# A change to a kernel

A Trainium2 kernel in raw Bass. Each change is traced through the code before it is run; then its result is given, and at the end why.

## The inputs

From the reference program:

~~~python
kernel_name = 'mk_vit_tower_d4_tok_img256_r4_88068c'
~~~

The reference program's inputs, by name, type and shape:

~~~text
x: float32 [128, 64, 64, 1]
L0_tok_p_w: float32 [32, 3]
L0_tok_p_b: float32 [32]
L0_tok_fw: float32 [4, 2, 32, 32, 12, 12, 2]
L0_tok_w1_w: float32 [4, 32, 32]
L0_tok_w1_b: float32 [4, 32]
L0_tok_w2_w: float32 [4, 32, 32]
L0_tok_w2_b: float32 [4, 32]
L0_tok_q1_w: float32 [4, 32]
L0_tok_q1_b: float32 [4]
L0_tok_q2_w: float32 [1, 4]
L0_tok_q2_b: float32 [1]
L0_attn_q_weight: float32 [64, 64]
L0_ffn_gate_w: float32 [64, 8]
L0_ffn_gate_b: float32 [8]
L0_ffn_w1: float32 [8, 64, 256]
L0_ffn_b1: float32 [8, 256]
L0_ffn_w2: float32 [8, 256, 64]
L0_ffn_b2: float32 [8, 64]
L1_attn_wqv_w: float32 [1536, 64]
L1_attn_wqv_b: float32 [1536]
L1_attn_wk: float32 [8, 64]
L1_attn_fanin_w: float32 [64, 64]
L1_attn_fanin_b: float32 [64]
L1_ffn_router_w: float32 [8, 64]
L1_ffn_w1: float32 [8, 64, 64]
L1_ffn_b1: float32 [8, 64]
L1_ffn_w2: float32 [8, 64, 64]
L1_ffn_b2: float32 [8, 64]
L2_attn_Wqkv: float32 [192, 64]
L2_attn_ln1_g: float32 [64]
L2_attn_ln1_b: float32 [64]
L2_attn_W1: float32 [64, 64]
L2_attn_b1: float32 [64]
L2_attn_W2: float32 [64, 64]
L2_attn_b2: float32 [64]
L2_attn_ln2_g: float32 [64]
L2_attn_ln2_b: float32 [64]
L2_ffn_Wr: float32 [64, 8]
L2_ffn_br: float32 [8]
L2_ffn_W1: float32 [8, 64, 128]
L2_ffn_b1: float32 [8, 128]
L2_ffn_W2: float32 [8, 128, 64]
L2_ffn_b2: float32 [8, 64]
L2_ffn_gamma: float32 [64]
L2_ffn_beta: float32 [64]
L3_attn_w_norm1: float32 [64]
L3_attn_w_qkv: float32 [64, 192]
L3_attn_w_out: float32 [64, 64]
L3_attn_b_out: float32 [64]
L3_attn_w_norm2: float32 [64]
L3_ffn_W_gat: float32 [64, 16]
L3_ffn_att_src: float32 [4, 4]
L3_ffn_att_dst: float32 [4, 4]
L3_ffn_b_gat: float32 [16]
L3_ffn_ln_gamma: float32 [16]
L3_ffn_ln_beta: float32 [16]
L3_ffn_W1: float32 [4, 64, 128]
L3_ffn_b1: float32 [4, 128]
L3_ffn_W2: float32 [4, 128, 64]
L3_ffn_b2: float32 [4, 64]
L3_ffn_edge_index: int32 [2, 262144]
~~~

## The kernel

This version passes the check below. Parts that the changes do not touch are left out, as marked.

~~~python
import numpy as np
from contextlib import ExitStack, contextmanager
import concourse.bass as bass
from concourse import mybir
F32 = mybir.dt.float32
I32 = mybir.dt.int32
BF16 = mybir.dt.bfloat16
ALU = mybir.AluOpType
ACT = mybir.ActivationFunctionType
AX = mybir.AxisListType.X
P = 128
NB = 128
S = 64
D = 64
TILES = NB * S // P
IT = 16
# ... lines 17 to 22 left out
        self.ctx = ctx
        self.bank = [ctx.enter_context(nc.psum_tensor(f"bank{i}", [P, 512], F32)) for i in range(8)]
# ... lines 25 to 29 left out
        self.ident, self.ones, self.upto, self.before, self.iota = c["ident"], c["ones"], c["upto"], c["before"], c["iota"]
        self.falling, self.heads, self.halves, self.own_tile, self.own_half = c["falling"], c["heads"], c["halves"], c["own_tile"], c["own_half"]
        self.of_image, self.same_image, self.pick_row = c["of_image"], c["same_image"], c["pick_row"]
        self.minus_image, self.eight = c["minus_image"], c["eight"]
    def sb(self, name, shape, dt=F32, ctx=None):
        n = self.built[name] = self.built.get(name, 0) + 1
        return (ctx or self.ctx).enter_context(self.nc.sbuf_tensor(name if n == 1 else f"{name}_{n}", list(shape), dt))
# ... lines 37 to 106 left out
    sp = np.zeros((4, KQ, KYG, KX, 2, GI))
# ... lines 108 to 161 left out
def fno_prelude(t, d, f):
# ... lines 163 to 166 left out
    with ExitStack() as ctx:
        sb = lambda name, shape: t.sb("fp_" + name, shape, ctx=ctx)
# ... lines 169 to 176 left out
        with t.stage("even_in", "odd_in", "small_in", "fold_done", "fold_turned", "s_done", "s_moved", "b_sum", "qb_done", "own", "even_kept", "odd_kept", "proj_kept", "proj_ready") as \
                (block, even_in, odd_in, small_in, fold_done, fold_turned, s_done, s_moved, b_sum, qb_done, own, even_kept, odd_kept, proj_kept, proj_ready):
            raw_in, kept = (even_in, odd_in), (even_kept, odd_kept)
# ... lines 180 to 248 left out
        sb = lambda name, shape: t.sb("f_" + name, shape, ctx=ctx)
# ... lines 250 to 260 left out
def fno(t, d, ranks):
# ... lines 262 to 268 left out
    with ExitStack() as ctx:
# ... lines 270 to 272 left out
        sb = lambda name, shape, dt=F32: t.sb("f_" + name, shape, dt, ctx=ctx)
# ... lines 274 to 296 left out
        with t.stage(*names) as (block, g_loaded, x0_done, x0_moved, x1_done, x1_moved, lift_done, lift_moved, q0_done, q0_moved,
# ... lines 298 to 379 left out
            def _(p):
                for k in range(SEND_STEPS):
                    p.wait_ge(placed, k // PART_STEPS + 1)
                    p.wait_ge(rows_in[k // PART_STEPS % 2], 16 * (k // PART_STEPS // 2 + 1))
                    p.wait_ge(y_done, send_at(k) + 1)
                    ranks.send(p, k, 0, STEP_COLS // 2, sent[k % HD_SENDS])
                    p.wait_ge(y_done, send_at(k) + 4)
                    ranks.send(p, k, STEP_COLS // 2, STEP_COLS, sent[k % HD_SENDS])
                for j in range(HD_SENDS):
                    p.wait_ge(sent[j], 16 * STEP_COLS * SEND_STEPS // HD_SENDS)
                p.sem_inc(scattered, 1)
            @block.tensor
            def _(pe):
# ... lines 393 to 422 left out
                def mix(u, half):
                    gi, l = u // LAYERS, u % LAYERS
                    for k4 in range(KX // 4):
# ... lines 426 to 434 left out
                        for j in range(4):
                            kx = k4 * 4 + j
                            for r in range(2):
                                for kg in range(KYG):
                                    for q in range(2):
# ... lines 440 to 443 left out
                                        lo = (1 - r) * CH
# ... lines 445 to 550 left out
            def _(act):
# ... lines 552 to 612 left out
                def in_modes(u, ch):
                    for b in range(4):
# ... lines 615 to 617 left out
                        act.activation(dst, t.bank[6 + b % 2][:, 0:288].rearrange("p (k m b) -> p k m b", k=KYG, b=2), ACT.Copy).then_inc(e_moved, 1)
                def head(gi):
                    act.wait_ge(q_added, CHUNKS * LAYERS * (gi + 1))
                    for hf in range(2):
                        act.activation(qa[:, hf, :], qa[:, hf, :], ACT.Relu, bias=f.qb[:, 0:1]).then_inc(relu_done, 1)
                    for n in range(2):
                        act.wait_ge(o_done, 2 * gi + n + 1)
                        act.activation(hq[:, n * 8:(n + 1) * 8, :], t.bank[n][:, :].rearrange("p (k d) -> p k d", d=D), ACT.Identity, bias=const["q2_b_rep"][:, 0:1]).then_inc(o_moved, 1)
# ... lines 626 to 646 left out
            def _(v):
                c = Chain(v, own)
                def rank_part(n):
# ... lines 650 to 659 left out
                    lo, hi = rank_items(n)
# ... lines 661 to 720 left out
        def _(act):
            if centre:
                act.wait_ge(centred, 1)
            act.activation(tmp, base, ACT.Square).then_inc(squared, 1)
            act.wait_ge(var_ready, 1)
            act.activation(var, var, ACT.Sqrt).then_inc(std_ready, 1)
def turn_stage(t, src, dst):
    nc = t.nc
    with t.stage("turned", "moved") as (block, turned, moved):
        G = src.shape[1] // GT
        @block.tensor
        def _(pe):
            for g in range(G):
                if g >= 2:
                    pe.wait_ge(moved, g - 1)
                for k in range(GT):
                    last = pe.transpose(t.bank[g % 2][0:D, k * P:(k + 1) * P], src[:, g * GT + k, :], t.ident[:, :])
                last.then_inc(turned, 1)
        @block.scalar
        def _(act):
            for g in range(G):
                act.wait_ge(turned, g + 1)
                act.activation(dst[0:D, g * 512:(g + 1) * 512], t.bank[g % 2][0:D, :], ACT.Copy).then_inc(moved, 1)
def l0_attention(t, q_w):
    nc = t.nc
    with ExitStack() as ctx:
# ... lines 747 to 752 left out
            def _(v):
                v.memset(att[:], 0.0)
        with nc.Fori(0, STEPS) as it:
# ... lines 756 to 758 left out
            with t.stage("q_done", "q_moved", "s_done", "a_ready", "v_done", "h_added") as (block, q_done, q_moved, s_done, a_ready, v_done, h_added):
                @block.tensor
                def _(pe):
                    def values(g):
                        pe.wait_ge(a_ready, g + 1)
                        if g >= 2:
                            pe.wait_ge(h_added, g - 1)
# ... lines 766 to 768 left out
                    for g in range(G):
                        if g >= 2:
                            pe.wait_ge(q_moved, g - 1)
                        pe.matmul(t.bank[g % 2][0:D, :], q_w, xt[0:D, g * 512:(g + 1) * 512], start=True, stop=True).then_inc(q_done, 1)
# ... lines 773 to 783 left out
                def _(act):
                    for g in range(G):
                        if g >= 2:
                            act.wait_ge(v_done, g - 1)
                        act.wait_ge(s_done, g + 1)
                        for hf in range(2):
                            r = slice(hf * S, hf * S + S)
                            sc = t.bank[2 + g % 2][r, :].rearrange("p (k c) -> p k c", c=P)[:, :, r]
                            last = act.activation(att[r, g % 2, :, r], sc, ACT.Sigmoid)
                        last.then_inc(a_ready, 1)
                @block.vector
                def _(v):
                    def add(g):
                        v.wait_ge(v_done, g + 1)
                        hg = t.h[:, bass.ds(it * IT + g * GT, GT), :]
                        v.tensor_tensor(hg, hg, t.bank[4 + g % 2][:, 0:GT * D].rearrange("p (k d) -> p k d", d=D), ALU.add).then_inc(h_added, 1)
                    for g in range(G):
                        v.wait_ge(q_done, g + 1)
# ... lines 802 to 857 left out
class TopTwoGate:
    def __init__(self, t, ctx, gw):
        self.t, self.gw = t, gw
        self.b = GateBuffers(t, ctx, "e1", TILES, 8)
# ... lines 862 to 888 left out
class ImageGate:
# ... lines 890 to 907 left out
    def vector(self, v, c, bank, l_done, gates):
# ... lines 909 to 916 left out
        load, over = b.p1[:, 0, :], b.p2[:, 0, :]
        c.link(v.tensor_scalar(load, t.bank[3][:, 0:8], float(S), None, ALU.mult))
        c.link(v.tensor_scalar(over, load, self.cap, None, ALU.is_gt))
# ... lines 920 to 922 left out
        c.link(v.tensor_tensor(load, load, over, ALU.mult))
# ... lines 924 to 977 left out
def experts(t, name, make_gate, E, F, act_fn, w1, b1, w2, b2, pick, base, finish, gain=None, shift=None, beside=None):
# ... lines 979 to 984 left out
    with ExitStack() as ctx:
        sb = lambda n, shape: t.sb(f"{name}_{n}", shape, ctx=ctx)
# ... lines 987 to 999 left out
        h_bank, g_bank, y_bank, o_bank, l_bank = t.bank[0:4], t.bank[4:6], t.bank[6], t.bank[7], t.bank[2]
        gate_sems = [n for n in ("shifted", "exped", "picked", "counted", "mean_ready", "logit_done", "shares", "load_done", "apart", "spread_ready", "g_done")]
# ... lines 1002 to 1020 stand in the diff
            def _(pe):
                def turn_in(j):
# ... lines 1023 to 1064 left out
                def seconds(p):
                    g, v = p // pairs, p % pairs
                    if v == 0:
                        if g >= 1:
                            pe.wait_ge(y_moved, g)
                        pe.matmul(y_bank[0:D, :], b2[0:E, :], gate_t[0:E, g % 2, :], start=True, stop=False, skip_group_check=True)
                    pe.wait_ge(gated, 2 * p + 2)
                    for j in range(2):
                        n = 2 * p + j
                        half = slice(j * D, j * D + D)
                        pe.matmul(y_bank[half, :], w2[:, 2 * v + j, :], hid[:, n % HR, :], start=(j == 1 and v == 0), stop=(v == pairs - 1), skip_group_check=True).then_inc(y_done, 1)
# ... lines 1076 to 1112 left out
            def _(act):
# ... lines 1114 to 1122 left out
                for i in range(CK):
                    squares(i)
                    root(i)
                    for j in range(4 * i, 4 * i + 4):
                        act.wait_ge(xt_turned, j + 1)
                        act.activation(xt[:, j * 512:(j + 1) * 512], t.bank[j % 2][:, :], ACT.Copy).then_inc(xt_moved, 1)
                gate.scalar(act)
                def turned_gates(g):
# ... lines 1131 to 1133 left out
                    act.activation(gate_t[:, g % 2, :], o_bank[:, :], ACT.Copy).then_inc(gt_moved, 1)
                def move_out(g):
# ... lines 1136 to 1138 left out
                    act.activation(yt[:, g % 2, :], y_bank[:, :], ACT.Copy).then_inc(y_moved, 1)
                turned_gates(0)
                for n in range(GS * units):
# ... lines 1142 to 1151 left out
                    act.activation(hid[:, n % HR, :], h_bank[n % 4][:, :], act_fn, bias=b1[:, s:s + 1]).then_inc(u_moved, 1)
# ... lines 1153 to 1161 left out
            def _(v):
                c = Chain(v, own)
                def norm_in(i):
                    hi = t.h[:, i * IT:(i + 1) * IT, :]
                    c.link(v.tensor_reduce(mean[:], hi, AX, ALU.add))
# ... lines 1167 to 1171 left out
                    v.tensor_tensor(x[:, :, 0, :], hi, bc(mean[:], D), ALU.add).then_inc(centred, 1)
# ... lines 1173 to 1199 left out
                def add_out(i):
                    hi = t.h[:, i * IT:(i + 1) * IT, :]
                    c.link(v.tensor_tensor(hi, hi, acc[:, i * IT:(i + 1) * IT, :], ALU.add))
                def guard_out(i):
                    hi = t.h[:, i * IT:(i + 1) * IT, :]
                    ai, lo, to = acc[:, i * IT:(i + 1) * IT, :], x[:, :, 0, :], sq[:]
                    big = 3.4028234663852886e38
                    c.link(v.tensor_scalar(to, ai, 0.0, 1e4, ALU.is_gt, ALU.mult))
                    c.link(v.tensor_scalar(lo, ai, 0.0, -1e4, ALU.is_lt, ALU.mult))
# ... lines 1209 to 1222 left out
                def norm_out_c(i):
                    hi, ai = t.h[:, i * IT:(i + 1) * IT, :], acc[:, i * IT:(i + 1) * IT, :]
# ... lines 1225 to 1258 left out
def dense_stage(t, src_t, w, dst, width, base=None, K=D + 1):
    per = 512 // width if width > D else GT
    IT = dst.shape[1]
    with t.stage("m_done", "m_moved") as (block, m_done, m_moved):
        @block.tensor
        def _(pe):
            for g in range(IT // per):
                if g >= 2:
                    pe.wait_ge(m_moved, g - 1)
                for k in range(per):
                    n = g * per + k
                    last = pe.matmul(t.bank[g % 2][:, k * width:(k + 1) * width], src_t[0:K, n * P:(n + 1) * P], w, start=True, stop=True)
                last.then_inc(m_done, 1)
        @block.vector
        def _(v):
            for g in range(IT // per):
                v.wait_ge(m_done, g + 1)
                b = t.bank[g % 2][:, 0:per * width].rearrange("p (k d) -> p k d", d=width)
                if base is None:
                    v.tensor_copy(dst[:, g * per:(g + 1) * per, :], b).then_inc(m_moved, 1)
                else:
                    v.tensor_tensor(dst[:, g * per:(g + 1) * per, :], b, base[:, g * per:(g + 1) * per, :], ALU.add).then_inc(m_moved, 1)
# ... lines 1281 to 1328 left out
            def _(act):
                for n in range(2 * G):
                    act.wait_ge(low_done, n + 1)
                    if n >= 2:
                        act.wait_ge(e_used, n - 1)
                    act.activation(sbuf(n, ex), sbuf(n, low), ACT.Exp).then_inc(ex_done, 1)
# ... lines 1335 to 1385 left out
        def _(pe):
            for g in range(G):
                if g >= 2:
                    pe.wait_ge(m_moved, g - 1)
                pe.matmul(t.bank[g % 2][0:D, :], w, xt[0:D + 1, g * 512:(g + 1) * 512], start=True, stop=True).then_inc(m_done, 1)
        @block.scalar
        def _(act):
            for g in range(G):
                act.wait_ge(m_done, g + 1)
                act.activation(dst[0:D, g * 512:(g + 1) * 512], t.bank[g % 2][0:D, :], func).then_inc(m_moved, 1)
# ... lines 1396 to 1404 left out
        def _(v):
            v.memset(xt[D:D + 1, :], 1.0)
            v.memset(qt[D:D + 1, :], 1.0)
            v.memset(va[:, :, D:D + 1], 1.0)
    return x, y, z, xt, qt, va
def l2_attention(t, wq, wkv, g1, b1, w1, w2, g2, b2):
    nc = t.nc
    with ExitStack() as ctx:
        x, y, z, xt, qt, va = attention_buffers(t, ctx, "a2")
        with nc.Fori(0, STEPS) as it:
# ... lines 1415 to 1421 left out
            act_dense_stage(t, xt, w1, qt, ACT.Gelu)
# ... lines 1423 to 1428 left out
        def _(v):
            v.tensor_tensor(out, a, b, ALU.add)
def l3_attention(t, n1, wq, wkv, wo, n2):
    nc = t.nc
    with ExitStack() as ctx:
        x, y, z, xt, qt, va = attention_buffers(t, ctx, "a3")
        with nc.Fori(0, STEPS) as it:
# ... lines 1436 to 1439 left out
            linear_attention(t, xt, wq, wkv, qt, y, va, z)
            turn_stage(t, z, xt)
# ... lines 1442 to 1452 stand in the diff
        sb = lambda name, shape: t.sb("a1_" + name, shape, ctx=ctx)
        x = sb("x", [P, GP, 2, D])
# ... lines 1455 to 1460 left out
        wsum = sb("wsum", [D + 1, NH])
        ks = sb("k", [P, 2, NH, S])
# ... lines 1463 to 1468 stand in the diff
        at = sb("at", [P, 2, 4, P])
        ot = sb("ot", [P, 2, GP, S])
        sg = sb("sg", [P, GP, S])
        y = sb("y", [P, GP, S])
        sums, den_b, turn_b, q_b, any_b, out_b = t.bank[0:2], t.bank[2], t.bank[3], t.bank[4:6], t.bank[6], t.bank[7]
# ... lines 1474 to 1480 stand in the diff
            def _(v):
                v.memset(xt[D:D + 1, :, :, :], 1.0)
# ... lines 1483 to 1493 stand in the diff
            @block.vector
            def _(v):
# ... lines 1496 to 1516 left out
                def gated(g):
                    v.wait_ge(sg_done, g + 1)
                    if g >= 1:
                        v.wait_ge(fan_done, g)
                    v.tensor_tensor(y[:], ot[:, g % 2], sg[:], ALU.mult).then_inc(y_ready, 1)
                def add(g):
                    v.wait_ge(fan_done, g + 1)
                    hg = t.h[:, g * GP:(g + 1) * GP, :]
                    v.tensor_tensor(hg, hg, any_b[:, :].rearrange("p (k d) -> p k d", d=D), ALU.add).then_inc(h_added, 1)
                c.link(v.tensor_reduce(wsum[:], wq.rearrange("p (h w) -> p h w", w=D), AX, ALU.add))
                v.tensor_scalar(wsum[:], wsum[:], -1.0, None, ALU.mult).then_inc(wsum_ready, 1)
                centre(0)
                variance(0)
# ... lines 1530 to 1540 stand in the diff
                        g, r = k // GP, k % GP
                        if g + 1 < GROUPS and r == 3 and i == 2:
                            centre(g + 1)
                        if g + 1 < GROUPS and r == 3 and i == 7:
                            variance(g + 1)
                        if g + 1 < GROUPS and r == 3 and i == 13:
# ... lines 1547 to 1553 stand in the diff
            @block.scalar
            def _(act):
                def turned_in(g, j):
                    act.wait_ge(xt_turned, 2 * g + j + 1)
                    if g >= 2:
                        act.wait_ge(out_done, GP * (g - 1))
                    b = any_b[:, :].rearrange("p (k m q i) -> p k m q i", k=4, m=2, q=Q4)
                    now = slice(4 * j, 4 * j + 4)
                    act.activation(xt[0:D, g % 2, now, :], any_b[0:D, :].rearrange("p (k s) -> p k s", k=4), ACT.Copy)
                    for m in range(2):
                        act.activation(xq[0:D, g % 2, now].rearrange("p k (q m i) -> p m k q i", q=Q4, m=2)[:, m], b[0:D, :, m], ACT.Copy)
                    for m in range(2):
                        r = slice(m * D, (m + 1) * D)
                        last = act.activation(xk[r, g % 2, now, :], any_b[r, :].rearrange("p (k m s) -> p m k s", k=4, m=2)[:, m], ACT.Copy)
                    last.then_inc(xt_moved, 1)
                def keys(k):
                    act.wait_ge(xt_moved, k // 4 + 1)
                    if k >= 2:
                        act.wait_ge(sum_done, I16 * (k - 1))
# ... lines 1573 to 1578 stand in the diff
                def root(g):
                    act.wait_ge(var_ready, g + 1)
                    act.activation(var[:], var[:], ACT.Sqrt).then_inc(std_ready, 1)
                def exp1(k):
                    act.wait_ge(sum_done, I16 * (k + 1))
                    act.activation(ex[:], sums[k % 2][:, :], ACT.Exp, scale=-0.125).then_inc(ex_done, 1)
                def log(k):
                    act.wait_ge(den_done, k + 1)
                    act.activation(ln[:], den_b[:, :], ACT.Ln, bias=1.0).then_inc(ln_done, 1)
                def exp2(k):
                    act.wait_ge(add_done, k + 1)
                    if k >= 2:
                        act.wait_ge(out_done, k - 1)
                    act.activation(a[:, k % 2].rearrange("p h s -> p (h s)"), sums[k % 2][:, :], ACT.Exp, scale=-0.125).then_inc(a_done, 1)
                def values(k):
                    act.wait_ge(vf_done, k + 1)
                    if k >= 2:
                        act.wait_ge(out_done, k - 1)
                    for m in range(2):
                        last = act.activation(vf[:, k % 2, :, m, :], any_b[:, :].rearrange("p (h w) -> p h w", w=D), ACT.Copy, scale=t.of_image[:, m:m + 1])
                    last.then_inc(vf_moved, 1)
                def backs(k):
                    act.wait_ge(vb_done, k + 1)
                    act.activation(vb[:, k % 2].rearrange("p m c w -> p (m c w)"), any_b[:, :], ACT.Copy).then_inc(vb_moved, 1)
                def move(k):
                    act.wait_ge(turn_done, k + 1)
                    if k >= 2:
                        act.wait_ge(out_done, k - 1)
                    for m in range(2):
                        last = act.activation(at[:, k % 2, :, m * S:(m + 1) * S].rearrange("p c (q i) -> p c q i", q=Q4),
                                              turn_b[:, :].rearrange("p (c q m i) -> p m c q i", q=Q4, m=2, i=I16)[:, m], ACT.Copy)
                    last.then_inc(at_moved, 1)
                def outs(k):
                    act.wait_ge(out_done, k + 1)
                    if k >= 2 * GP and k % GP == 0:
                        act.wait_ge(y_ready, k // GP - 1)
                    act.activation(ot[:, k // GP % 2, k % GP, :], out_b[:, k % 2 * S:k % 2 * S + S], ACT.Copy).then_inc(o_moved, 1)
                def gate(g):
                    act.wait_ge(o_moved, GP * (g + 1))
                    if g >= 1:
                        act.wait_ge(y_ready, g)
                    act.activation(sg[:], ot[:, g % 2], ACT.Sigmoid, scale=1.702).then_inc(sg_done, 1)
                squares(0)
                root(0)
# ... lines 1623 to 1653 stand in the diff
                free = [None]
                def take_any(then):
                    if free[0] is not None:
# ... lines 1657 to 1661 left out
                    for n in range(4):
                        last = pe.transpose(any_b[:, n * P:(n + 1) * P], x[:, 4 * j + n].rearrange("p a d -> p (a d)"), t.ident[:, :])
                    last.then_inc(xt_turned, 1)
# ... lines 1665 to 1671 stand in the diff
                    last.then_inc(q_done, 1)
                def offsets(k):
                    pe.wait_ge(ks_done, k + 1)
                    if k >= 2:
                        pe.wait_ge(a_done, k - 1)
# ... lines 1677 to 1686 stand in the diff
                    if k >= 1:
                        pe.wait_ge(ln_done, k)
                    pe.matmul(den_b[:, :], t.same_image[:, :], ex[:], start=True, stop=True).then_inc(den_done, 1)
                def add_log(k):
                    pe.wait_ge(ln_done, k + 1)
                    pe.matmul(sums[k % 2][:, :], t.eight[:, :], ln[:], start=False, stop=True, skip_group_check=True).then_inc(add_done, 1)
                def values(k):
                    pe.wait_ge(xt_moved, k // 4 + 1)
                    take_any((vf_moved, k + 1))
                    pe.matmul(any_b[:, :], xq[:, k // GP % 2, k % GP, :], wvf, start=True, stop=True).then_inc(vf_done, 1)
                def backs(k):
                    take_any((vb_moved, k + 1))
# ... lines 1699 to 1701 left out
                    last.then_inc(vb_done, 1)
                def turn(k):
                    pe.wait_ge(a_done, k + 1)
                    if k >= 1:
                        pe.wait_ge(at_moved, k)
                    for n in range(4):
                        last = pe.transpose(turn_b[:, n * P:(n + 1) * P], a[:, k % 2, 2 * n:2 * n + 2, :].rearrange("p e s -> p (e s)"), t.ident[:, :])
                    last.then_inc(turn_done, 1)
                def out(k):
                    pe.wait_ge(at_moved, k + 1)
                    pe.wait_ge(vf_moved, k + 1)
                    pe.wait_ge(vb_moved, k + 1)
                    if k >= 2:
                        pe.wait_ge(o_moved, k - 1)
                    dst = out_b[:, k % 2 * S:k % 2 * S + S]
                    for e in range(NH):
                        pe.matmul(dst, vf[:, k % 2, e].rearrange("p m w -> p (m w)"), a[:, k % 2, e, :], start=(e == 0), stop=False, skip_group_check=True)
                    for n in range(4):
                        for m in range(2):
                            last = pe.matmul(dst[m * D:(m + 1) * D, :], vb[:, k % 2, m, n, :], at[:, k % 2, n, m * S:(m + 1) * S], start=False, stop=(n == 3), skip_group_check=True)
                    last.then_inc(out_done, 1)
                def fan_in(g):
                    pe.wait_ge(y_ready, g + 1)
                    take_any((h_added, g + 1))
# ... lines 1726 to 1729 left out
                    last.then_inc(fan_done, 1)
# ... lines 1731 to 1734 left out
                for k in range(TILES + 1):
                    g, r = k // GP, k % GP
                    for i in range(I16):
# ... lines 1738 to 1763 left out
LISTED = EDGES + NODES
COLS = LISTED // P
RUN = 64
CHUNKS_E = LISTED // (P * RUN)
ROWS = LISTED // RUN
HD, EX = 4, 4
# ... lines 1770 to 1774 left out
class Scatter:
# ... lines 1776 to 1779 left out
    def fetch(self, sp, step, loaded):
        sp.dma_start(self.idx[:], self.place[:, bass.ds(step * self.n, self.n)]).then_inc(loaded, 16)
        sp.dma_start(self.rows[:], self.edges[:, bass.ds(step * self.n, self.n), :]).then_inc(loaded, 16)
    def fetch_all(self, sp, loaded):
        sp.dma_start(self.idx[:], self.place).then_inc(loaded, 16)
        sp.dma_start(self.rows[:], self.edges).then_inc(loaded, 16)
        sp.wait_ge(loaded, 32)
    def send_some(self, p, first, count, sent):
        for k in range(first, first + count):
            p.indirect_dma_start(out=self.dst, out_offset=bass.IndirectOffsetOnAxis(ap=self.idx[:, k:k + 1], axis=0),
                                 in_=self.rows[:, k, :], in_offset=None).then_inc(sent, 16)
    def send(self, p, sent):
        for k in range(self.n):
            p.indirect_dma_start(out=self.dst, out_offset=bass.IndirectOffsetOnAxis(ap=self.idx[:, k:k + 1], axis=0),
                                 in_=self.rows[:, k, :], in_offset=None).then_inc(sent, 16)
        p.wait_ge(sent, 16 * self.n)
PARTS = 4
QC = COLS // PARTS
# ... lines 1798 to 1807 left out
def rank_items(n):
# ... lines 1809 to 1817 left out
    lo = start + sum(per[m % 4] for m in range(origin, n))
    return min(lo, end), min(lo + per[n % 4], end)
class EdgeRank:
    def __init__(self, t, ctx, d):
        sb = lambda name, shape, dt=F32: t.sb("r_" + name, shape, dt, ctx=ctx)
# ... lines 1823 to 1828 left out
        self.key = sb("key", [P, COLS], BF16)
# ... lines 1830 to 1856 left out
    def send(self, p, k, lo, hi, sent):
        for j in range(lo, hi):
            at = k % PART_STEPS * STEP_COLS + j
            p.indirect_dma_start(out=self.dst, out_offset=bass.IndirectOffsetOnAxis(ap=self.pos[:, k // PART_STEPS, at:at + 1], axis=0),
                                 in_=self.rows[:, k // PART_STEPS % 2, at, :], in_offset=None).then_inc(sent, 16)
def clamp_edges(t, d, rank):
    with ExitStack() as ctx:
        sb = lambda name, shape, dt=F32: t.sb("s_" + name, shape, dt, ctx=ctx)
        edges = sb("edges", [P, COLS, 2], I32)
        node, source, mask = [sb(k, [P, COLS]) for k in ("node", "source", "mask")]
        low = sb("low", [P, COLS], I32)
        minus = sb("minus", [1, 2], I32)
        with t.stage("f_loaded", "own", "clamped", "sent") as (block, loaded, own, clamped, sent):
            @block.sync
            def _(sp):
                sp.dma_start(edges[:], d["edges"]).then_inc(loaded, 16)
                sp.wait_ge(clamped, 1)
                sp.dma_start(d["listed"], edges[:]).then_inc(sent, 16)
                sp.dma_start(d["sorted2"][0:1, :], minus[:]).then_inc(sent, 16)
                sp.wait_ge(sent, 32)
            @block.vector
            def _(v):
# ... lines 1879 to 1881 left out
                v.wait_ge(loaded, 16)
# ... lines 1883 to 1895 left out
def find_starts(t, d, start):
    with ExitStack() as ctx:
        where = t.sb("s_where", [P, TILES], I32, ctx=ctx)
        with t.stage("pool_sent", "f_loaded", "sent") as (block, gathered, loaded, sent):
            @block.gpsimd
            def _(p):
                p.wait_ge(loaded, 16)
                for k in range(TILES):
                    p.indirect_dma_start(out=start[:, 0, k:k + 1], out_offset=None, in_=d["place2"],
                                         in_offset=bass.IndirectOffsetOnAxis(ap=where[:, k:k + 1], axis=0)).then_inc(gathered, 16)
                p.wait_ge(gathered, 16 * TILES)
            @block.sync
            def _(sp):
                sp.dma_start(where[:], d["place1"][0:NODES].rearrange("(k p) -> p k", p=P), allow_slow_non_contiguous=True).then_inc(loaded, 16)
                sp.wait_ge(gathered, 16 * TILES)
                sp.dma_start(d["starts"][0:NODES].rearrange("(k p) -> p k", p=P), start[:, 0, :], allow_slow_non_contiguous=True).then_inc(sent, 16)
                sp.wait_ge(sent, 16)
                sp.dma_start(start[:, 1, :], d["starts"][1:NODES + 1].rearrange("(k p) -> p k", p=P), allow_slow_non_contiguous=True).then_inc(sent, 16)
                sp.wait_ge(sent, 32)
def graph_attention(t, d, start, wg, att_src, att_dst, b_gat, gamma, beta, scores):
    nc = t.nc
    NEG = -1e30
    with ExitStack() as outer:
        tails = t.sb("g_tails", [P, CHUNKS_E, 3, 20], ctx=outer)
        with ExitStack() as ctx:
# ... lines 1921 to 1928 left out
                def _(v):
                    c = Chain(v, own)
                    c.link(v.tensor_copy(tab_w[:, 0:16], wg))
                    for n, a in enumerate((att_src, att_dst)):
                        c.link(v.tensor_tensor(prod[:], wg, a, ALU.mult))
                        c.link(v.tensor_reduce(tab_w[:, 16 + HD * n:16 + HD * (n + 1)], prod[:].rearrange("p (h e) -> p h e", e=EX), AX, ALU.add))
            with nc.Fori(0, STEPS) as it:
# ... lines 1936 to 1938 left out
                with t.stage("sent") as (block, sent):
                    @block.sync
                    def _(sp):
                        sp.dma_start(d["table"].rearrange("(i k p) f -> i p k f", p=P, k=IT)[bass.ds(it, 1)].squeeze(0), tab[:]).then_inc(sent, 16)
                        sp.wait_ge(sent, 16)
# ... lines 1944 to 1963 left out
            def chunk(fetched, now):
                with t.stage("f_loaded", "own", "staged", "pool_gathered", "em", "ee_ready", "st_ready", "sent") as (block, loaded, own, staged, gathered, em, ee_ready, st_ready, sent):
# ... lines 1966 to 1968 left out
                        def _(p):
                            p.wait_ge(staged, 1)
                            p.indirect_dma_start(out=g0[:, k_in, :], out_offset=None, in_=d["table"], in_offset=bass.IndirectOffsetOnAxis(ap=first[:, k_in:k_in + 1], axis=0)).then_inc(gathered, 16)
                            for j in range(RUN):
                                p.indirect_dma_start(out=g[:, k_in, j, :], out_offset=None, in_=d["table"], in_offset=bass.IndirectOffsetOnAxis(ap=idx[:, k_in, j:j + 1], axis=0)).then_inc(gathered, 16)
                            p.wait_ge(gathered, 16 * (RUN + 1))
                    @block.sync
                    def _(sp):
                        if fetched is not None:
                            for dst, off in ((es, 1), (ep, 0)):
                                src = flat2[off:off + LISTED, :].rearrange("(c p j) w -> c p j w", p=P, j=RUN)[bass.ds(c_in, 1)].squeeze(0)
                                sp.dma_start(dst[:, k_in], src).then_inc(loaded, 16)
                            sp.wait_ge(loaded, 32)
                        if now is not None:
                            sp.wait_ge(st_ready, 1)
                            sp.dma_start(d["states"].rearrange("(c p j) f -> c p (j f)", p=P, j=RUN)[bass.ds(now[0], 1)].squeeze(0), st[:].rearrange("p j h f -> p (j h f)")).then_inc(sent, 16)
                            sp.wait_ge(sent, 16)
                    @block.vector
                    def _(v):
                        c = Chain(v, own)
                        if fetched is not None:
                            v.wait_ge(loaded, 32)
# ... lines 1991 to 2014 left out
                        kept = keep[:].unsqueeze(1).broadcast_to([P, HD, RUN])
# ... lines 2016 to 2039 left out
                        def _(act):
                            act.wait_ge(em, 1)
                            act.activation(r[:], r[:], ACT.Exp).then_inc(ee_ready, 1)
                            act.activation(e[:], e[:], ACT.Exp).then_inc(ee_ready, 1)
# ... lines 2044 to 2048 left out
        with ExitStack() as ctx:
# ... lines 2050 to 2058 left out
                def _(pe):
                    for n in range(CHUNKS_E):
                        if n >= 2:
                            pe.wait_ge(moved, n - 1)
                        for k in range(3):
                            last = pe.transpose(t.bank[n % 2][0:20, k * P:(k + 1) * P], tails[:, n, k, :], t.ident[:, :])
                        last.then_inc(turned, 1)
                @block.vector
                def _(v):
                    for n in range(CHUNKS_E):
                        v.wait_ge(turned, n + 1)
                        v.tensor_copy(line[:, :, n * P:(n + 1) * P], t.bank[n % 2][0:20, 0:3 * P].rearrange("p (k r) -> p k r", r=P)).then_inc(moved, 1)
# ... lines 2071 to 2087 left out
                def _(act):
                    act.wait_ge(diffs, 1)
                    act.activation(ww[:], ww[:], ACT.Exp).then_inc(exped, 1)
                    act.activation(line[:, 1, :], line[:, 1, :], ACT.Exp).then_inc(exped, 1)
            with t.stage("turned", "moved", "own", "sent") as (block, turned, moved, own, sent):
                @block.tensor
                def _(pe):
                    for n in range(CHUNKS_E):
                        if n >= 2:
                            pe.wait_ge(moved, n - 1)
                        for k in range(2):
                            last = pe.transpose(t.bank[n % 2][:, k * 20:(k + 1) * 20], back[:, k, n * P:(n + 1) * P], t.ident[0:20, 0:20])
                        last.then_inc(turned, 1)
# ... lines 2101 to 2113 left out
                def _(sp):
                    sp.wait_ge(own, 2)
                    dst = d["carries"][1:ROWS + 1, :].rearrange("(c p) f -> p c f", p=P)
                    sp.dma_start(dst, co[:].rearrange("p c h f -> p c (h f)")).then_inc(sent, 16)
                    sp.dma_start(d["carries"][0:1, :], ww[0:1, 0:ST]).then_inc(sent, 16)
                    sp.wait_ge(sent, 32)
# ... lines 2120 to 2135 left out
                def _(p):
                    p.wait_ge(staged, 1)
                    for k in range(TILES):
                        p.indirect_dma_start(out=se[:, k].rearrange("p h f -> p (h f)"), out_offset=None, in_=d["states"], in_offset=bass.IndirectOffsetOnAxis(ap=end[:, k:k + 1], axis=0)).then_inc(gathered, 16)
                        p.indirect_dma_start(out=sc[:, k].rearrange("p h f -> p (h f)"), out_offset=None, in_=d["carries"], in_offset=bass.IndirectOffsetOnAxis(ap=row[:, 1, k:k + 1], axis=0)).then_inc(gathered, 16)
                    p.wait_ge(gathered, 32 * TILES)
                @block.scalar
                def _(act):
                    act.wait_ge(diffs, 1)
                    act.activation(wa[:], wa[:], ACT.Exp).then_inc(exped, 1)
                    act.activation(wb[:], wb[:], ACT.Exp).then_inc(exped, 1)
                    act.wait_ge(var_ready, 1)
                    act.activation(s2[:], s2[:], ACT.Sqrt).then_inc(std_ready, 1)
# ... lines 2149 to 2196 left out
def shape_constants():
# ... lines 2198 to 2208 left out
    c["own_tile"] = row[:, None] // 2 == np.arange(TILES)
    c["own_half"] = row[:, None] % 2 == row // S
    image, query, from_image = (row // 16) % 2, row % 16, row // 64
# ... lines 2212 to 2218 stand in the diff
def rows(v):
    return np.tile(v[None], (P, 1))
def with_bias(w, b):
    return np.concatenate([w, b[None]], 0)
def experts_in(w1):
    E, _, F = w1.shape
# ... lines 2225 to 2227 left out
def experts_out(w2):
    E, F, _ = w2.shape
    return w2.reshape(E * F // P, P, D).transpose(1, 0, 2)
def tower_layout(inp):
    w = {}
    w["a0_q"] = inp["L0_attn_q_weight"]
    for key, pre, gate in (("e0", "L0_ffn_", None), ("e1", "L1_ffn_", None)):
# ... lines 2235 to 2247 left out
    w["pick_pairs"] = np.concatenate([two, rest(two), two, rest(two)], 0)
    w["e0_gate"], w["e0_gate_b"] = inp["L0_ffn_gate_w"], rows(inp["L0_ffn_gate_b"])
    w["e1_gate"] = inp["L1_ffn_router_w"].T
# ... lines 2251 to 2273 left out
def edge_layout(edge_index):
    loops = np.arange(NODES, dtype=edge_index.dtype)
    listed = np.concatenate([np.stack([loops, loops]), edge_index], 1)
    return np.ascontiguousarray(listed.T).reshape(P, COLS, 2)
def load_stage(t, pairs):
    with t.stage("f_loaded") as (block, loaded):
        @block.sync
        def _(sp):
            for dst, src in pairs:
                sp.dma_start(dst[:], src).then_inc(loaded, 16)
            sp.wait_ge(loaded, 16 * len(pairs))
def vit_tower(nc, const, fno_in, weights, edges, out):
    with ExitStack() as ctx:
# ... lines 2287 to 2292 left out
        for name, shape, dt in (("listed", [P, COLS, 2], I32), ("sorted1", [LISTED, 2], I32), ("sorted2", [LISTED + 1, 2], I32),
# ... lines 2294 to 2309 left out
        l0_attention(t, w["a0_q"][:])
        with ExitStack() as side:
# ... lines 2312 to 2321 stand in the diff
        graph_attention(t, d, start, w["gat_w"][:], w["gat_src"][:], w["gat_dst"][:], w["gat_b_gat"][:], w["gat_ln_gamma"][:], w["gat_ln_beta"][:], scores)
        experts(t, "e3", lambda ctx: ScoreGate(t, ctx, scores[:]), 4, 128, ACT.Gelu, w["e3_w1"], w["e3_b1"], w["e3_w2"], w["e3_b2"], w["pick_half"], None, "add")
        with t.stage("sent") as (block, sent):
            @block.sync
            def _(sp):
                sp.dma_start(out, t.h[:]).then_inc(sent, 16)
                sp.wait_ge(sent, 16)
# ... lines 2329 to 2349 left out
~~~

## The check

Each version is built for the chip and then run in the instruction-level simulator with its race detector on. The run must end, and the outputs must be finite and agree with the reference within bounds. A version can fail by a data race, a semaphore race, a deadlock, NaN or inf, wrong values, a read of memory that it has not written, or a refusal by the build. The simulator fills memory that was never written with NaN and refuses most reads of bytes that still belong to an earlier tile.

## Change 1, to the kernel above

~~~diff
--- before.py
+++ after.py
@@ -1002,19 +1002,22 @@
         with t.stage(*names, *gate_sems, "f_loaded", "pool_first0", "pool_first1") as (block, own, centred, squared, var_ready, std_ready, x_ready, xt_turned, xt_moved, l_done, each_ready,
                                              gt_turned, gt_moved, u_done, u_moved, g_spread, gated, y_done, y_moved, o_done, o_used, *_, loaded, sent0, sent1):
             if beside is not None:
-                @block.sync
-                def _(sp):
-                    beside.fetch_all(sp, loaded)
+                scatter, first_send, sends = beside
+                if first_send == 0:
+                    @block.sync
+                    def _(sp):
+                        scatter.fetch_all(sp, loaded)
                 @block.gpsimd
                 def _(p):
-                    p.wait_ge(loaded, 32)
-                    rounds = FIRST_SENDS // STEP_SENDS
+                    if first_send == 0:
+                        p.wait_ge(loaded, 32)
+                    rounds = sends // STEP_SENDS
                     for n in range(rounds):
                         if n < 2 * GS:
                             p.wait_ge(xt_moved, n // 2 + 1)
                         else:
                             p.wait_ge(y_done, (n - 2 * GS) * GS * units // (rounds - 2 * GS) + 1)
-                        beside.send_some(p, n * STEP_SENDS, STEP_SENDS, (sent0, sent1)[n % 2])
+                        scatter.send_some(p, first_send + n * STEP_SENDS, STEP_SENDS, (sent0, sent1)[n % 2])
                     p.wait_ge(sent0, 16 * STEP_SENDS * (rounds // 2))
                     p.wait_ge(sent1, 16 * STEP_SENDS * (rounds // 2))
             @block.tensor
@@ -1442,11 +1445,14 @@
             dense_stage(t, xt, wo, z[:], D, base=x[:])
             norm_stage(t, z[:], x[:], 1e-6, centre=False, gain=n2, add_src=True)
             add_stage(t, h, h, x[:])
-TILE_SENDS = 28
-FIRST_SENDS = 320
+TILE_SENDS = 25
+FIRST_SENDS = 352
+ACT_SLOTS = 2
 STEP_SENDS = 4
 def l1_attention(t, wq, wk, wvf, wvb, fan, fan_b, by_row):
     nc, NH, Q4, I16, RD, GP = t.nc, 8, 4, 16, 3, 8
+    V16 = I16 - ACT_SLOTS
+    step_of = lambda n: n // V16 * I16 + n % V16
     GROUPS = TILES // GP
     SENDS = 8
     with ExitStack() as ctx:
@@ -1463,6 +1469,8 @@
         vf = sb("vf", [P, 2, NH, 2, D])
         vb = sb("vb", [P, 2, 2, 4, D])
         top = sb("top", [P, RD, Q4, NH * S])
+        over = sb("over", [P, ACT_SLOTS, Q4, NH, S])
+        qs = sb("qs", [P, 2, ACT_SLOTS, NH * Q4])
         ex = sb("ex", [P, 512])
         ln = sb("ln", [P, 512])
         a = sb("a", [P, 2, NH, S])
@@ -1474,7 +1482,7 @@
         own_xt = lambda k, m: xt[:, k // GP % 2, k % GP, m * S:(m + 1) * S]
         names = ["own", "centred", "squared", "var_ready", "std_ready", "x_ready", "xt_turned", "xt_moved",
                  "wsum_ready", "ks_done", "q_done", "top_done", "sum_done", "ex_done", "den_done", "ln_done", "add_done", "a_done",
-                 "turn_done", "at_moved", "vf_done", "vf_moved", "vb_done", "vb_moved", "out_done", "o_moved", "sg_done", "y_ready", "fan_done", "h_added"]
+                 "turn_done", "at_moved", "vf_done", "vf_moved", "vb_done", "vb_moved", "out_done", "o_moved", "sg_done", "y_ready", "fan_done", "h_added", "over_done", "qs_ready"]
         names += [f"pool_row{n}" for n in range(SENDS)]
         with t.stage("z") as (block, z):
             @block.vector
@@ -1483,11 +1491,11 @@
                 v.memset(xq[D:D + 1, :, :, :], 1.0)
         with t.stage(*names) as (block, own, centred, squared, var_ready, std_ready, x_ready, xt_turned, xt_moved,
                                  wsum_ready, ks_done, q_done, top_done, sum_done, ex_done, den_done, ln_done, add_done, a_done,
-                                 turn_done, at_moved, vf_done, vf_moved, vb_done, vb_moved, out_done, o_moved, sg_done, y_ready, fan_done, h_added, *sent):
+                                 turn_done, at_moved, vf_done, vf_moved, vb_done, vb_moved, out_done, o_moved, sg_done, y_ready, fan_done, h_added, over_done, qs_ready, *sent):
             @block.gpsimd
             def _(p):
                 for k in range(TILES):
-                    p.wait_ge(top_done, I16 * k + 1)
+                    p.wait_ge(top_done, V16 * k + 1)
                     by_row.send_some(p, FIRST_SENDS + k * TILE_SENDS, TILE_SENDS, sent[k % SENDS])
                 for one in sent:
                     p.wait_ge(one, 16 * TILE_SENDS * TILES // SENDS)
@@ -1530,11 +1538,11 @@
                 scaled(0)
                 for k in range(TILES):
                     v.wait_ge(ks_done, k + 1)
-                    v.wait_ge(q_done, k + 1)
-                    for i in range(I16):
-                        n = k * I16 + i
+                    v.wait_ge(qs_ready, k + 1)
+                    for i in range(V16):
+                        n = k * V16 + i
                         if n >= RD:
-                            v.wait_ge(sum_done, n - RD + 1)
+                            v.wait_ge(sum_done, step_of(n - RD) + 1)
                         q = q_b[k % 2][:, :].rearrange("p (h q i) -> p i q h", h=NH, q=Q4)[:, i].unsqueeze(3).broadcast_to([P, Q4, NH, S])
                         kk = ks[:, k % 2].unsqueeze(1).broadcast_to([P, Q4, NH, S])
                         v.tensor_tensor(top[:, n % RD].rearrange("p q (h s) -> p q h s", s=S), q, kk, ALU.max).then_inc(top_done, 1)
@@ -1547,7 +1555,7 @@
                             scaled(g + 1)
                         if g >= 1 and r == 1 and i == 4:
                             gated(g - 1)
-                        if g >= 1 and r == 1 and i == 14:
+                        if g >= 1 and r == 1 and i == 13:
                             add(g - 1)
                 gated(GROUPS - 1)
                 add(GROUPS - 1)
@@ -1573,6 +1581,22 @@
                     for e in range(NH):
                         last = act.activation(ks[:, k % 2, e, :], xk[:, k // GP % 2, k % GP, :], ACT.Copy, scale=wk[:, e:e + 1])
                     last.then_inc(ks_done, 1)
+                def over_keys(k, part):
+                    slot, q = part // Q4, part % Q4
+                    if part == 0:
+                        act.wait_ge(qs_ready, k + 1)
+                        act.wait_ge(ks_done, k + 1)
+                    if q == 0 and k >= 1:
+                        act.wait_ge(sum_done, I16 * (k - 1) + V16 + slot + 1)
+                    for e in range(NH):
+                        at_q = e * Q4 + q
+                        last = act.activation(over[:, slot, q, e, :], ks[:, k % 2, e, :], ACT.Relu, scale=-1.0, bias=qs[:, k % 2, slot, at_q:at_q + 1])
+                    if q == Q4 - 1:
+                        last.then_inc(over_done, 1)
+                def hold(k):
+                    act.wait_ge(q_done, k + 1)
+                    held = q_b[k % 2][:, :].rearrange("p (n i) -> p i n", i=I16)[:, V16:I16, :]
+                    act.activation(qs[:, k % 2], held, ACT.Copy).then_inc(qs_ready, 1)
                 def squares(g):
                     act.wait_ge(centred, g + 1)
                     act.activation(sq[:], x[:, :, 0, :], ACT.Square).then_inc(squared, 1)
@@ -1623,31 +1647,45 @@
                 turned_in(0, 0)
                 keys(0)
                 turned_in(0, 1)
+                hold(0)
+                def over_some(k, lo, hi):
+                    if k < TILES:
+                        for part in range(lo, hi):
+                            over_keys(k, part)
                 for k in range(TILES + 1):
                     g, r = k // GP, k % GP
                     if k >= 1:
                         exp1(k - 1)
+                    over_some(k, 0, 1)
+                    if k >= 1:
                         log(k - 1)
+                    over_some(k, 1, 2)
                     if g >= 1 and r == 1:
                         gate(g - 1)
                     if k >= 1:
                         exp2(k - 1)
                     if g + 1 < GROUPS and r == 3:
                         squares(g + 1)
+                    over_some(k, 2, 4)
                     if k < TILES:
                         values(k)
                     if g + 1 < GROUPS and r == 3:
                         root(g + 1)
                     if k >= 1:
                         move(k - 1)
+                    over_some(k, 4, 5)
                     if k < TILES:
                         backs(k)
                     if k + 1 < TILES:
                         keys(k + 1)
+                    over_some(k, 5, 6)
                     if k >= 1:
                         outs(k - 1)
+                    over_some(k, 6, 8)
                     if g + 1 < GROUPS and 5 <= r < 7:
                         turned_in(g + 1, r - 5)
+                    if k + 1 < TILES:
+                        hold(k + 1)
                 gate(GROUPS - 1)
             @block.tensor
             def _(pe):
@@ -1665,7 +1703,8 @@
                 def queries(k):
                     pe.wait_ge(xt_moved, k // 4 + 1)
                     if k >= 2:
-                        pe.wait_ge(top_done, I16 * (k - 1))
+                        pe.wait_ge(top_done, V16 * (k - 1))
+                        pe.wait_ge(over_done, ACT_SLOTS * (k - 1))
                     for e in range(NH):
                         for m in range(2):
                             last = pe.matmul(q_b[k % 2][m * D:(m + 1) * D, e * S:(e + 1) * S], wq[:, e * D:(e + 1) * D], own_xt(k, m), start=True, stop=True)
@@ -1677,10 +1716,14 @@
                     pe.matmul(sums[k % 2][:, :], t.minus_image[:, :], ks[:, k % 2].rearrange("p h s -> p (h s)"), start=True, stop=False, skip_group_check=True)
                     pe.matmul(sums[k % 2][:, :], xq[:, k // GP % 2, k % GP, :], wsum[:].unsqueeze(2).broadcast_to([D + 1, NH, S]), start=False, stop=False, skip_group_check=True)
                 def step(k, i):
-                    n = k * I16 + i
-                    pe.wait_ge(top_done, n + 1)
+                    n = k * V16 + i
+                    if i < V16:
+                        pe.wait_ge(top_done, n + 1)
+                    else:
+                        pe.wait_ge(over_done, ACT_SLOTS * k + i - V16 + 1)
                     for q in range(Q4):
-                        last = pe.matmul(sums[k % 2][32 * q:32 * q + 32, :], t.pick_row[:, i, :], top[:, n % RD, q, :], start=False, stop=(i == I16 - 1), skip_group_check=True)
+                        rhs = top[:, n % RD, q, :] if i < V16 else over[:, i - V16, q].rearrange("p h s -> p (h s)")
+                        last = pe.matmul(sums[k % 2][32 * q:32 * q + 32, :], t.pick_row[:, i, :], rhs, start=False, stop=(i == I16 - 1), skip_group_check=True)
                     last.then_inc(sum_done, 1)
                 def den(k):
                     pe.wait_ge(ex_done, k + 1)
@@ -2212,7 +2255,7 @@
     c["of_image"] = image[:, None] == np.arange(2)
     c["same_image"] = image[:, None] == image
     col = np.arange(32)
-    c["minus_image"] = -1.0 * (from_image[:, None] == image[None, :])
+    c["minus_image"] = np.where(query < 16 - ACT_SLOTS, -1.0, 1.0)[None, :] * (from_image[:, None] == image[None, :])
     c["eight"] = 8.0 * np.eye(P)
     c["pick_row"] = 2.0 * ((from_image[:, None, None] == (col // 16)[None, None]) & (np.arange(16)[None, :, None] == (col % 16)[None, None]))
     return {k: np.ascontiguousarray(v.astype(f32)) for k, v in c.items()}
@@ -2312,10 +2355,11 @@
             by_row = Scatter(t, side, "by_row", COLS, d["place2"].rearrange("(p c) w -> p (c w)", p=P),
                              d["sorted1"].rearrange("(p c) w -> p c w", p=P), d["sorted2"])
             experts(t, "e0", lambda ctx: TopOneGate(t, ctx, w["e0_gate"][:], w["e0_gate_b"][:]), 8, 256, ACT.Relu, w["e0_w1"], w["e0_b1"], w["e0_w2"], w["e0_b2"], w["pick"], None, "guard",
-                    beside=by_row)
+                    beside=(by_row, 0, FIRST_SENDS))
             l1_attention(t, w["a1_q"][:], w["a1_k"][:], w["a1_vf"][:], w["a1_vb"][:], w["a1_out"][:], w["a1_out_b"][:], by_row)
-        find_starts(t, d, start)
-        experts(t, "e1", lambda ctx: TopTwoGate(t, ctx, w["e1_gate"][:]), 8, 64, ACT.Gelu, w["e1_w1"], w["e1_b1"], w["e1_w2"], w["e1_b2"], w["pick_pairs"], "kept", "add")
+            find_starts(t, d, start)
+            experts(t, "e1", lambda ctx: TopTwoGate(t, ctx, w["e1_gate"][:]), 8, 64, ACT.Gelu, w["e1_w1"], w["e1_b1"], w["e1_w2"], w["e1_b2"], w["pick_pairs"], "kept", "add",
+                    beside=(by_row, FIRST_SENDS + TILES * TILE_SENDS, COLS - FIRST_SENDS - TILES * TILE_SENDS))
         l2_attention(t, w["a2_q"][:], w["a2_kv"][:], w["a2_ln1_g"][:], w["a2_ln1_b"][:], w["a2_w1"][:], w["a2_w2"][:], w["a2_ln2_g"][:], w["a2_ln2_b"][:])
         experts(t, "e2", lambda ctx: ImageGate(t, ctx, w["e2_gate"][:]), 8, 128, ACT.Gelu, w["e2_w1"], w["e2_b1"], w["e2_w2"], w["e2_b2"], w["pick_half"], "own", "norm", w["e2_gamma"][:], w["e2_beta"][:])
         l3_attention(t, w["a3_norm1"][:], w["a3_q"][:], w["a3_kv"][:], w["a3_out"][:], w["a3_norm2"][:])
~~~

### Trace

1. Diff in order.
   - `experts`: `beside` becomes a triple `(scatter, first_send, sends)`. The load and its wait are conditional, and `rounds` comes from `sends`.
   - Constants: `TILE_SENDS` 25, `FIRST_SENDS` 352, `ACT_SLOTS` 2, with `V16` = 14 and `step_of`.
   - New SBUF `over` and `qs`; new semaphores `over_done` and `qs_ready`.
   - The gpsimd wait is rescaled to `V16`. The vector loop is cut to 14 steps and waits on `qs_ready`; `add` moves from i 14 to 13.
   - Scalar gains `over_keys`, `hold` and the interleaved `over_some`.
   - Tensor: `queries` gets an extra wait, and `step` chooses between `top` and `over`.
   - `minus_image` changes sign for queries 14 and 15.
   - `find_starts` and e1 move inside `side`, and e1 gets `beside`.

2. Do the sends cover every column once? The old total is 320 + 64·28 = 2112, which would be `COLS`. It now divides as 352 in e0, 64·25 = 1600 in l1, and 2112 − 1952 = 160 in e1, starting at 1952. Both 352 and 160 divide by 4, giving 88 and 40 rounds. Both are even, so `16 * STEP_SENDS * (rounds // 2)` is 2816 and 1280 on each semaphore, exact. In l1 each semaphore gets 8 tiles · 25 · 16 = 3200, equal to `16 * TILE_SENDS * TILES // SENDS`. The ranges meet with no gap or overlap.

3. Can the gpsimd waits in e1 be met? With 512-column groups, GS is 16. Rounds 0 to 31 wait for `xt_moved` 1 to 16, and CK·4 = 16 increments exist. Rounds 32 to 39 wait for `y_done` of (n−32)·GS·units//8 + 1; the last is 7/8 of the total plus 1, below GS·units. Nothing divides by zero since 40 > 32. In e0 the divisor is 56 and the last wait is 55/56 of the total plus 1, also reachable.

4. Is the index data alive and loaded in e1? `scatter.fetch_all` ran in e0's stage, and l1 already sends from those buffers in a later stage without reloading. `side` now encloses e1, so the buffers are not released. The removed wait on `loaded` belongs only to the unloaded branch. `find_starts` reads `place1` and `place2`; the sends write `sorted2`, so moving 160 sends after it takes nothing from it. The printed consumer that follows the sort is `graph_attention`, after e1.

5. Is the arithmetic the same? A vector step gives max(q,k); `pick_row` weights it 2, `wsum` brings −q and `minus_image` −k: 2max − q − k. An offloaded step gives Relu(−k + q) = max(q,k) − k, doubled to 2max − 2k. The wanted result then needs +k. `np.where(query < 16 - ACT_SLOTS, -1.0, 1.0)[None, :]` puts +1 on output columns 14 and 15 of each sixteen. The matmul's stationary columns are the output partitions, whose `query` is row % 16, the same i that `pick_row` selects. The sign is on the right axis.

6. Is the layout right? `queries` writes head e at columns e·64, so a column is e·64 + q·16 + i. `"p (n i) -> p i n"` with i = 16 gives n = 4e + q; slicing 14:16 leaves [128, 2, 32], matching `qs[:, k % 2]`. The bias index `e * Q4 + q` is that n. `over[:, slot, q, e, :]` is flattened as `(h s)`, the order of `top`. All 4·8 pieces of a slot are written before its increment at part 3 or 7, and both slots are written at k = 0 before PE reads them. Bias is a [P,1] SBUF operand and scale an immediate, legal for ScalarE, which may also read PSUM.

7. Could ACT's `hold` collide with VectorE on `q_b`? Vector now waits for `qs_ready` ≥ k+1 before its first read of bank k%2, so it starts after ACT's read completes. `hold(k+1)` reads the other bank. `hold(k+2)` follows `q_done`, whose writer `queries(k+2)` waits `V16 * (k + 1)`, all vector reads of tile k. The PSUM collision that the Trainium skill describes for two engines in one bank and quadrant is kept apart.

8. Slot reuse. Vector n = 13 waits step_of(10)+1 = 11. n = 14 (tile 1, i 0) waits step_of(11)+1 = 12; n = 17 waits step_of(14)+1 = 17, because tile 0 has sixteen sums. The last, n = 895, waits step_of(892)+1 = 1008+10+1 = 1022, the step that read that slot. `over` slot 0 at k = 1 waits 0+14+1 = 15, tile 0's step 14; slot 1 waits 16. Both are exact. `ks` bank reuse: `keys(k)` waits sums of tile k−2, which follow both its tops and its overs. `qs` reuse after two tiles is read and written by in-order ScalarE, with the PE waits on `over_done` between them. New reads after writes on ScalarE carry waits: `qs_ready` and `ks_done` at part 0.

9. Deadlock at the start? ACT runs `keys(0)`, `turned_in(0, 1)`, `hold(0)`. `hold(0)` needs `queries(0)`, which waits `xt_moved` ≥ 1 from earlier ACT work. `over_some(0, …)` then needs only finished items, interleaved with `values(0)` and `backs(0)`. No ring appears in the printed lines.

10. Deadlock in a middle tile? PE `step(k, 14)` needs over parts 0 to 3, behind `exp1`, `log` and `exp2` of k−1. `step(k, 15)` needs part 7, behind `values(k)`, `move(k-1)`, `backs(k)` and `outs(k-1)`. So PE must issue `out(k-1)` before step 15 of tile k. The placement inside `for i in range(I16)` is left out; no claim is made about it. `turned_in` and `hold(k+1)` come after part 7, so they do not delay it. `hold(k+1)` needs `queries(k+1)`, whose `over_done` wait is `ACT_SLOTS * k`, tile k−1's, already past.

11. Does moving `add(g-1)` to i = 13 hold up PE? Vector stops there for `fan_done`, having issued all 14 tops of the tile. PE's steps 14 and 15 now use `over`, not vector, so PE can reach `fan_in` even if late in the tile. `gated` at i = 4 precedes it. The i = 13 `scaled` call still falls inside `range(V16)`.

12. Last tile and space. At k = 64 `over_some` and `hold` are skipped, and `exp1(63)` waits 1024 sums, all produced. l1 grows by 16384 + 512 bytes per partition, while e1 carries about 25 KB of scatter buffers, as e0 did. A full total cannot be formed.

13. Forecast: a pass. The riskiest new access is ACT's `hold` on a `q_b` bank shared with VectorE; `v.wait_ge(qs_ready, k + 1)` closes it. The remaining risks are the unseen PE position of `out(k-1)`, which could deadlock, and SBUF space.

Verdict before the run: it passes the check (chance of passing: 81 in 100).

### Result

The version passed the check. It also gave the right result on a Trainium2 chip.

## Why change 1 passed

A near version failed with a data race:

~~~text
PsumBankConflict: PSUM bank conflict (core 0): Activation READ(bank4) and the earlier DVE READ(bank4) both use PSUM bank 4, partitions 0-31, and nothing orders them: the earlier instruction is DVE instruction #4342 and engine Activation is only synchronized with DVE instructions through #4337.
Prior Instruction I-54308 : DVE TensorTensor out=[dt.float32@a1_top_set+4096:[[6144, 128], [1, 2048]]] in=[dt.float32@bank4_set+2:[[512, 128], [16, 4], [64, 8], [0, 64]], dt.float32@a1_k_set:[[1024, 128], [0, 4], [1, 512]]] op=AluOpType.max  update:S[top_done]++1
[cut]
~~~

From that version to this one:

~~~diff
--- before.py
+++ after.py
@@ -1539,5 +1539,5 @@
                 for k in range(TILES):
                     v.wait_ge(ks_done, k + 1)
-                    v.wait_ge(q_done, k + 1)
+                    v.wait_ge(qs_ready, k + 1)
                     for i in range(V16):
                         n = k * V16 + i
@@ -1585,9 +1585,6 @@
                     slot, q = part // Q4, part % Q4
                     if part == 0:
-                        act.wait_ge(q_done, k + 1)
+                        act.wait_ge(qs_ready, k + 1)
                         act.wait_ge(ks_done, k + 1)
-                        held = q_b[k % 2][:, :].rearrange("p (n i) -> p i n", i=I16)[:, V16:I16, :]
-                        act.activation(qs[:, k % 2], held, ACT.Copy).then_inc(qs_ready, 1)
-                        act.wait_ge(qs_ready, k + 1)
                     if q == 0 and k >= 1:
                         act.wait_ge(sum_done, I16 * (k - 1) + V16 + slot + 1)
@@ -1597,4 +1594,8 @@
                     if q == Q4 - 1:
                         last.then_inc(over_done, 1)
+                def hold(k):
+                    act.wait_ge(q_done, k + 1)
+                    held = q_b[k % 2][:, :].rearrange("p (n i) -> p i n", i=I16)[:, V16:I16, :]
+                    act.activation(qs[:, k % 2], held, ACT.Copy).then_inc(qs_ready, 1)
                 def squares(g):
                     act.wait_ge(centred, g + 1)
@@ -1647,4 +1648,5 @@
                 keys(0)
                 turned_in(0, 1)
+                hold(0)
                 def over_some(k, lo, hi):
                     if k < TILES:
@@ -1683,4 +1685,6 @@
                     if g + 1 < GROUPS and 5 <= r < 7:
                         turned_in(g + 1, r - 5)
+                    if k + 1 < TILES:
+                        hold(k + 1)
                 gate(GROUPS - 1)
             @block.tensor
~~~

The riskiest place is `hold`, where ScalarE reads `q_b[k % 2]`, a PSUM bank from which VectorE takes the q operand of each `ALU.max` of tile k (the other operand, `ks`, is in SBUF). Vector's `v.wait_ge(qs_ready, k + 1)` keeps it right: `qs_ready` is incremented by the ScalarE copy itself, so VectorE's first read of the bank follows ScalarE's last. On reuse, `queries(k)` waits `V16 * (k - 1)` on `top_done`, and `hold` waits `q_done`, so VectorE's earlier reads come first.

In the near version both engines started from `q_done`: VectorE at its loop, ScalarE inside `over_keys` at part 0. The message shows the pair: Activation reading bank4 with the earlier DVE read unordered. `bank4_set+2` and `a1_top_set+4096` fit i = 2 in slot 2 of an even tile. ScalarE knew DVE only through #4337, while the reader is #4342.

The rule comes from the skill page on PSUM and the message alike: two engines may not access one bank and quadrant together, reads against reads included. The kernel before the change had no such ScalarE read in its printed lines. Swapping the wait alone, leaving the copy in part 0, was not run.

The trace in hindsight. The forecast was right. Step 7 decided it, naming both the risk and the closing line. One number is false: step 8 says "1008+10+1 = 1022"; step_of(892) is 63·16 + 10 = 1018, so the wait is for 1019, still the step that read that slot. The argument stands. Step 10's list before part 7 is incomplete, leaving out among others `keys(k + 1)`, whose `sum_done` wait for `I16 * k` concerns tile k−1 and earlier.

Steps 3 (GS of 16), 4 (what reads `sorted2`), 10 and 11 (PE's place for `out` and `fan_in`) and 12 (scatter sizes) rest on left-out lines. The pass settles the open doubts over PE's order and SBUF space; the chip run also gave the right result.

To carry over. When a second engine is given a read of a PSUM bank that another engine already reads, check that one engine's first read waits on the other's completed read, because a shared wait on the producer does not order two readers.
